# A change to a kernel

A Trainium2 kernel in raw Bass. Each change is traced through the code before it is run; then its result is given, and at the end why.

## The inputs

From the reference program:

~~~python
kernel_name = 'mk_vit_tower_cls_d1_tok_img768_r4_3d304e'
~~~

The reference program's inputs, by name, type and shape:

~~~text
x: float32 [128, 224, 224, 3]
cls_tok: float32 [1, 1, 192]
L0_tok_W: float32 [3840, 192]
L0_tok_b: float32 [192]
L0_attn_Wq: float32 [192, 192]
L0_attn_Wk: float32 [192, 192]
L0_attn_Wv: float32 [192, 192]
L0_attn_Wo: float32 [192, 192]
L0_attn_anchor_w: float32 [6, 32, 6]
L0_attn_anchors: float32 [6, 6]
L0_attn_lam: float32 [6]
L0_ffn_weight_t: int8 [192, 192]
L0_ffn_bias: float32 [192]
~~~

## The kernel

This version passes the check below. Parts that the changes do not touch are left out, as marked.

~~~python
from contextlib import ExitStack
import concourse.bass as bass
from concourse import mybir
F32 = mybir.dt.float32
F32R = mybir.dt.float32r
BF16 = mybir.dt.bfloat16
I8 = mybir.dt.int8
ALU = mybir.AluOpType
ACT = mybir.ActivationFunctionType
AX_X = mybir.AxisListType.X
B, IMG, CH = 128, 224, 3
PT = 16
G = IMG // PT
HR = PT // 2
D = 192
H, HD = 6, 32
HG = H // 2
NTOK = G * G + 1
TP = NTOK + 1
TC = TP // 2
DC = D // 2
DA = 128
DB = D - DA
BIAS_LO = 96
NF = HR * PT
OW = HG * (HD + 1)
EA = 6
LN_EPS = 1e-5
SCALE = HD ** -0.5
ACT_INV = 50.0
EFF = 0.02 * 0.01
MAGIC = 12582912.0
GROUPS = 5
INTERIOR, LEFT, RIGHT = range(3)
Q, K, V, O = range(4)
class At:
    def __init__(self, k, r, mod):
        self.k, self.r, self.mod = k, r, mod
    def plus(self, j):
        return At(self.k, self.r + j, self.mod)
    @property
    def fixed(self):
        return isinstance(self.k, int)
    @property
    def n(self):
        return self.k * self.mod + self.r
    @property
    def slot(self):
        return self.r % self.mod
    def within(self, count):
        return not self.fixed or 0 <= self.n < count
    def reuses(self, slots):
        return not self.fixed or self.n >= slots
    def count(self, per, more):
        return self.k * (self.mod * per) + (self.r * per + more)
    def landed(self, per):
        return (self.k + (self.r // self.mod + 1)) * per
    def before(self, per):
        return (self.k + self.r // self.mod) * per
def vit_block(nc, x, cls_tok, tok_w, tok_b, wq, wk, wv, wo, anchor_w, anchors, lam, ffn_w, ffn_b, out):
    h_dram = nc.dram_tensor("h_scratch", (B, TP, D), F32).ap()
    xn_dram = nc.dram_tensor("xn_scratch", (B, TP, D), F32).ap()
    x_rows = x.rearrange("b (t r) w c -> t b (r w c)", r=PT)
    with ExitStack() as ctx:
        def sb(name, shape, dt=F32, where=ctx):
            return where.enter_context(nc.sbuf_tensor(name, shape, dt))
        def sem(name):
            return ctx.enter_context(nc.semaphore(name))
        banks = [ctx.enter_context(nc.psum_tensor(f"bank{i}", [128, 512], F32)) for i in range(8)]
# ... lines 70 to 76 left out
        ffn_w_bf = sb("ffn_w_bf", [DC, 2, D], BF16)
        ffn_bias = sb("ffn_bias", [TC, D])
        minus_half = sb("minus_half", [128, 16])
        h_t = sb("h_t", [B, 2, G + 1, D])
        xn_t = sb("xn_t", [B, G + 1, D])
        stats = sb("stats", [B, 2, G + 1, 6])
        ln = sb("ln", [B, 2, 8, G + 1])
        with ExitStack() as tokens:
            build_tokens(nc, locals())
        with ExitStack() as attention:
            build_attention(nc, locals())
def norm_factors(nc, link, st, v, half):
    link(nc.gpsimd.tensor_tensor(v[0], st[:, :, 1], st[:, :, 4], ALU.add))
    link(nc.gpsimd.tensor_tensor(v[1], st[:, :, 1], st[:, :, 4], ALU.subtract))
    link(nc.gpsimd.tensor_tensor(v[2], st[:, :, 2], st[:, :, 5], ALU.add))
    link(nc.gpsimd.tensor_tensor(v[3], v[1], v[1], ALU.mult))
    link(nc.gpsimd.tensor_scalar(v[4], v[2], 1.0 / D, LN_EPS, ALU.mult, ALU.add))
    link(nc.gpsimd.tensor_scalar(v[5], v[3], 0.25, 0.0, ALU.mult, ALU.add))
    link(nc.gpsimd.tensor_tensor(v[4], v[4], v[5], ALU.add))
    link(nc.gpsimd.tensor_tensor(v[6], v[4], half, ALU.pow))
    link(nc.gpsimd.tensor_scalar(v[7], v[0], -0.5, 0.0, ALU.mult, ALU.add))
def build_tokens(nc, s):
    (ctx, tokens, sb, sem, banks, ident, wa_hi, wa_lo, wb, wb_key, wo_hi, wo_lo, ffn_w_bf, ffn_bias, minus_half,
     h_dram, xn_dram, x_rows) = (
        s[n] for n in ("ctx", "tokens", "sb", "sem", "banks", "ident", "wa_hi", "wa_lo", "wb", "wb_key", "wo_hi",
                       "wo_lo", "ffn_w_bf", "ffn_bias", "minus_half", "h_dram", "xn_dram", "x_rows"))
    h_t, xn_t, stats, ln = (s[n] for n in ("h_t", "xn_t", "stats", "ln"))
    e_t = sb("e_t", [NF, 2, 2, 3, CH, 2, D], F32R, tokens)
    x_t = sb("x_t", [B, 2, PT * IMG * CH], F32, tokens)
    tok_bias = sb("tok_bias", [B, D], F32, tokens)
    x_landed = [sem(f"x_landed{i}") for i in range(2)]
    w_landed = sem("w_landed")
    small_landed = sem("small_landed")
    biases_landed = sem("biases_landed")
    cls_landed = sem("cls_landed")
    pads_stored = sem("pads_stored")
    zeroed = sem("zeroed")
    zeros_made = sem("zeros_made")
    ident_made = sem("ident_made")
    masks_made = sem("masks_made")
    crops_summed = sem("crops_summed")
    full_made = sem("full_made")
    high_copied = sem("high_copied")
    edge_made = sem("edge_made")
    edge_full = sem("edge_full")
    edge_high = sem("edge_high")
    w_high = sem("w_high")
    bias_step = sem("bias_step")
    prep = sem("prep")
    passed = sem("passed")
    w_turned = sem("w_turned")
    with ExitStack() as setup:
        assert GROUPS * CH == G + 1
        raw = h_t[:].rearrange("p a (g c) d -> p a g (c d)", c=CH)
        w_raw = xn_t[0:DC].rearrange("p j d -> p (j d)")[:, 0:8 * (DA + 2 * DB)].rearrange(
            "p (i a n) -> p i a n", i=4, a=2)
        ffn_raw = sb("ffn_raw", [DC, 2, D], I8, setup)
        aw_row = sb("aw_row", [DB + 1, H, HD, EA], F32, setup)
        an_row = sb("an_row", [DB + 1, H, EA], F32, setup)
        lam_row = sb("lam_row", [DB + 1, H], F32, setup)
        kb_row = sb("kb_row", [DB + 1, H, HD], F32, setup)
        m_right = sb("m_right", [NF, 1], F32, setup)
        m_left = sb("m_left", [NF, 1], F32, setup)
        assert B == NF
        space = x_t[:, 1, 0:17 * CH * D].rearrange("p (j n) -> p j n", n=CH * D)
        sums, edge_sum, edge = space[:, 0:4, :], space[:, 4:8, :], space[:, 8:11, :]
        full = space[:, 11:17, :].rearrange("p (s j) n -> p s j n", s=2)
        SETS = ((0, 0), (0, 1), (1, 0))
        EDGE = (1, 1)
        bias = slice(DB, DB + 1)
        def parts(rh, part, col):
            return (e_t[:, rh, part, col, :, i, :] for i in range(2))
        def colours(ap):
            return ap.rearrange("p (c d) -> p c d", c=CH)
        def by_group(ap):
            return ap.rearrange("p (j g d) -> p g d j", g=2, d=HD)
        def grouped(ap):
            return ap.rearrange("p (g d j) -> p g d j", g=2, d=HD)
        def weight(i, chunk, dst, p0, p1):
            src = banks[i][p0:p1, chunk * D:(chunk + 1) * D]
            dst = dst[p0:p1, i, :]
            return (src, dst) if i == V else (by_group(src), grouped(dst))
        with nc.Block() as block:
            @block.sync
            def _(sp):
                def load(dst, src, landed=small_landed):
                    sp.dma_start(dst, src).then_inc(landed, 16)
                sp.dma_start(raw[:, :, :, :].rearrange("p a g n -> p a (g n)"),
                             s["tok_w"].rearrange("(a p g) d -> p a (g d)", a=2, p=NF)).then_inc(w_landed, 16)
                for i, w in enumerate(("wq", "wk", "wv", "wo")):
                    by_half = s[w].rearrange("(a p) n -> p a n", p=DC)
                    load(w_raw[:, i, :, 0:D], by_half)
                    if i != O:
                        load(w_raw[:, i, :, D:DA + 2 * DB], by_half[:, :, DA:D])
                load(aw_row[bias], s["anchor_w"].rearrange("h d e -> (h d e)").rearrange("(o n) -> o n", o=1))
                load(an_row[bias], s["anchors"].rearrange("h e -> (h e)").rearrange("(o n) -> o n", o=1))
                load(lam_row[bias], s["lam"].rearrange("(o n) -> o n", o=1))
                load(ffn_raw[:].bitcast(mybir.dt.int32), s["ffn_w"].rearrange("(a p) n -> p a n", p=DC))
                sp.dma_start(x_t[:, 0, :], x_rows[0]).then_inc(x_landed[0], 16)
                load(tok_bias[:], s["tok_b"].rearrange("(o n) -> o n", o=1).broadcast_to([B, D]), biases_landed)
                load(ffn_bias[:], s["ffn_b"].rearrange("(o n) -> o n", o=1).broadcast_to([TC, D]), biases_landed)
                sp.wait_ge(biases_landed, 32)
            @block.gpsimd
            def _(pool):
                pool.memset(ident[:], 0.0).then_inc(zeroed, 1)
                pool.wait_ge(zeroed, 1)
                pool.affine_select(out=ident[:], in_=ident[:], compare_op=ALU.not_equal, fill=1.0, base=0,
                                   pattern=[[-1, 128]], channel_multiplier=1).then_inc(ident_made, 1)
                pool.memset(minus_half[:], -0.5).then_inc(ident_made, 1)
                rh, part = EDGE
                w = [raw[:, rh, g, :] for g in range(GROUPS)]
                pool.wait_ge(w_landed, 16)
                pool.wait_ge(masks_made, 2)
                nc.gpsimd.tensor_tensor(edge_sum[:, 0, :], w[0], w[2], ALU.add).then_inc(edge_made, 1)
                nc.gpsimd.tensor_tensor(edge_sum[:, 1, :], w[0], w[4], ALU.add).then_inc(edge_made, 1)
                nc.gpsimd.tensor_scalar(edge_sum[:, 2, :], w[4], m_left[:, 0:1], None, ALU.mult).then_inc(edge_made, 1)
                nc.gpsimd.tensor_scalar(edge_sum[:, 3, :], w[2], m_right[:, 0:1], None, ALU.mult).then_inc(edge_made, 1)
                pool.wait_ge(edge_made, 4)
                for col, (a, b) in ((INTERIOR, (edge_sum[:, 0, :], w[4])),
                                    (LEFT, (edge_sum[:, 0, :], edge_sum[:, 2, :])),
                                    (RIGHT, (edge_sum[:, 1, :], edge_sum[:, 3, :]))):
                    nc.gpsimd.tensor_tensor(edge[:, col, :], a, b, ALU.add).then_inc(edge_full, 1)
                pool.wait_ge(small_landed, 16 * (7 + 4))
                pool.wait_ge(edge_full, 3)
                nc.gpsimd.tensor_tensor(aw_row[bias], aw_row[bias],
                                        an_row[bias].unsqueeze(2).broadcast_to([1, H, HD, EA]), ALU.mult)\
                    .then_inc(bias_step, 1)
                pool.wait_ge(bias_step, 1)
                for col in range(3):
                    hi, lo = parts(rh, part, col)
                    pool.wait_ge(edge_high, col + 1)
                    nc.gpsimd.tensor_tensor(lo, colours(edge[:, col, :]), hi.bitcast(F32), ALU.subtract)\
                        .then_inc(edge_made, 1)
            @block.tensor
            def _(pe):
                pe.wait_ge(ident_made, 2)
                pe.wait_ge(small_landed, 16 * (7 + 4))
                for i in range(4):
                    for ic in range(2):
                        for oc in range(2):
                            rows = slice(ic * DA, (ic + 1) * DA) if i != O else slice(ic * DC, (ic + 1) * DC)
                            last = pe.transpose(banks[i][0:DA if i != O else DC, ic * D + oc * DC:ic * D + (oc + 1) * DC],
                                                w_raw[:, i, oc, rows], ident[0:DC, 0:DC])
                last.then_inc(w_turned, 1)
            @block.scalar
            def _(act):
                def high(src, dst, done, **scale):
                    nc.scalar.activation(dst, src, ACT.Copy, **scale).then_inc(done, 1)
                def high_parts(n):
                    for col in range(3):
                        act.wait_ge(full_made, 3 * n + col + 1)
                        hi, lo = parts(*SETS[n], col)
                        high(colours(full[:, n % 2, col, :]), hi, high_copied)
                act.wait_ge(small_landed, 16 * (7 + 4))
                high(ffn_raw[:], ffn_w_bf[:], w_high)
                act.wait_ge(w_turned, 1)
                for i in (Q, K, V):
                    scale = {"scale": SCALE} if i == K else {}
                    for chunk, dst in enumerate((wa_hi, wb)):
                        high(*weight(i, chunk, dst, 0, DA), w_high, **scale)
                high(banks[O][0:DC, 0:2 * D].rearrange("p (a n) -> p a n", a=2), wo_hi[:], w_high)
                high_parts(0)
                high_parts(1)
                for col in range(3):
                    act.wait_ge(edge_full, col + 1)
                    hi, lo = parts(*EDGE, col)
                    high(colours(edge[:, col, :]), hi, edge_high)
                high_parts(2)
            @block.vector
            def _(dve):
                dve.wait_ge(ident_made, 2)
                diag = ident[:, :].rearrange("p (a b) -> p a b", b=PT)
                for mask, cols in ((m_right, slice(0, HR)), (m_left, slice(HR, PT))):
                    nc.vector.tensor_reduce(out=mask[:], in_=diag[:, :, cols], axis=mybir.AxisListType.XY,
                                            op=ALU.add).then_inc(masks_made, 1)
                dve.wait_ge(masks_made, 2)
                dve.wait_ge(w_landed, 16)
                def complete(n, summed):
                    def add(j, a, b):
                        nc.vector.tensor_tensor(total[j], a, b, ALU.add).then_inc(crops_summed, 1)
                    rh, part = SETS[n]
                    w = [raw[:, rh, g, :] for g in range(GROUPS)]
                    total = [sums[:, j, :] for j in range(4)]
                    left_kept, right_kept = w[1], w[3]
                    if n:
                        dve.wait_ge(full_made, 3 * n)
                    if not part:
                        add(0, w[1], w[2])
                        add(1, w[3], w[4])
                        summed += 2
                        dve.wait_ge(crops_summed, summed)
                        left_kept, right_kept = total[0], total[1]
                    add(2, w[0], left_kept)
                    add(3, w[0], right_kept)
                    summed += 2
                    dve.wait_ge(crops_summed, summed)
                    out = [full[:, n % 2, col, :] for col in range(3)]
                    nc.vector.tensor_tensor(out[INTERIOR], total[2], right_kept, ALU.add).then_inc(full_made, 1)
                    nc.vector.scalar_tensor_tensor(out=out[LEFT], in0=right_kept, scalar=m_left[:, 0:1],
                                                   in1=total[2], op0=ALU.mult, op1=ALU.add).then_inc(full_made, 1)
                    nc.vector.scalar_tensor_tensor(out=out[RIGHT], in0=left_kept, scalar=m_right[:, 0:1],
                                                   in1=total[3], op0=ALU.mult, op1=ALU.add).then_inc(full_made, 1)
                    return summed
                def low_parts(n):
                    for col in range(3):
                        dve.wait_ge(high_copied, 3 * n + col + 1)
                        hi, lo = parts(*SETS[n], col)
                        nc.vector.tensor_tensor(lo, colours(full[:, n % 2, col, :]), hi.bitcast(F32),
                                                ALU.subtract).then_inc(prep, 1)
                def low(dst, src, hi, i):
                    if i == K:
                        ins = nc.vector.scalar_tensor_tensor(out=dst, in0=src, scalar=SCALE, in1=hi.bitcast(F32),
                                                             op0=ALU.mult, op1=ALU.subtract)
# ... lines 290 to 318 left out
                nc.vector.tensor_tensor(grouped(wb_key[BIAS_LO:BIAS_LO + 1, :]), key_bias,
                                        grouped(wb_key[bias, :]).bitcast(F32), ALU.subtract).then_inc(bias_step, 1)
    x_p = sb("x_p", [B, 2, 2, CH, NF], F32, tokens)
    xt_hi = sb("xt_hi", [NF, 2, 6, B], F32R, tokens)
    xt_lo = sb("xt_lo", [NF, 2, 6, B], F32R, tokens)
    low_sum = sb("low_sum", [B, 2, D], F32, tokens)
    reordered = sem("reordered")
# ... lines 326 to 335 left out
    def turned_bank(p, half):
        return banks[2 * p + half]
    def token_bank(p):
        return banks[4 + p]
    def rows(eng, step):
# ... lines 341 to 345 left out
        for t in range(G - 2, G):
            step(At(0, t, 2))
    def kept_rows(t, rh):
        return int(t.fixed and ((rh == 0 and t.n == 0) or (rh == 1 and t.n == G - 1)))
    LN_PER = 10
    with nc.Block() as block:
        @block.sync
        def _(sp):
            def step(t):
                if t.fixed and t.n == 0:
                    return
                if t.fixed and t.n == 1:
                    sp.wait_ge(cls_landed, 16)
                if t.reuses(2):
                    sp.wait_ge(reordered, t.count(G, -G))
                sp.dma_start(x_t[:, t.slot, :], x_rows[t.n]).then_inc(x_landed[t.slot], 16)
            rows(sp, step)
        @block.tensor
        def _(pe):
            def embed(t, j):
                p = j % 2
                pe.wait_ge(hi_made, t.count(G, j + 1))
                pe.wait_ge(lo_made, t.count(G, j + 1))
                if not (t.fixed and t.n == 0 and j < 2):
                    pe.wait_ge(h_made, t.count(G, j - 1))
                col = LEFT if j == 0 else RIGHT if j == G - 1 else INTERIOR
                acc = token_bank(p)
                for c in range(6):
                    rh, ch = c // 3, c % 3
                    e = e_t[:, rh, kept_rows(t, rh), col, ch, :, :]
                    if c < 5:
                        pe.matmul(acc[:, 0:2 * D], xt_hi[:, p, c, :], e.rearrange("p i d -> p (i d)"), start=c == 0,
                                  stop=False)
                    pe.matmul(acc[:, 0:D], xt_lo[:, p, c, :], e[:, 0, :], start=False, stop=False)
                    if c == 5:
                        last = pe.matmul(acc[:, 0:2 * D], xt_hi[:, p, c, :], e.rearrange("p i d -> p (i d)"),
                                         start=False, stop=True)
                last.then_inc(embedded, 1)
            def step(t):
                for j in range(G):
                    p = j % 2
                    pe.wait_ge(reordered, t.count(G, j + 1))
                    if not (t.fixed and t.n == 0 and j < 2):
                        pe.wait_ge(lo_made, t.count(G, j - 1))
                    for c in range(6):
                        rh, ch = c // 3, c % 3
                        last = pe.transpose(turned_bank(p, rh)[:, ch * B:(ch + 1) * B],
                                            x_p[:, p, rh, ch, :], ident[:])
                    last.then_inc(turned, 1)
                    if j > 0:
                        embed(t, j - 1)
                    elif not (t.fixed and t.n == 0):
                        embed(t.plus(-1), G - 1)
                if t.fixed and t.n == G - 1:
                    embed(t, G - 1)
            rows(pe, step)
        @block.scalar
        def _(act):
            def high_part(t, j):
                p = j % 2
                act.wait_ge(turned, t.count(G, j + 1))
                if not (t.fixed and t.n == 0 and j < 2):
                    act.wait_ge(embedded, t.count(G, j - 1))
                for rh in range(2):
                    last = nc.scalar.activation(xt_hi[:, p, 3 * rh:3 * rh + 3, :],
                                                turned_bank(p, rh)[:, 0:3 * B].rearrange("p (c b) -> p c b", b=B),
                                                ACT.Copy)
                last.then_inc(hi_made, 1)
            def step(t):
                act.wait_ge(x_landed[t.slot], t.landed(16))
                pix = x_t[:, t.slot, :].rearrange("b (r g c k) -> b g k r c", r=PT, g=G, c=PT)
                for j in range(G):
                    p = j % 2
                    if not (t.fixed and t.n == 0 and j < 2):
                        act.wait_ge(turned, t.count(G, j - 1))
                    for rh in range(2):
                        last = nc.scalar.activation(x_p[:, p, rh, :, :].rearrange("b k (r c) -> b k r c", c=PT),
                                                    pix[:, j, :, rh * HR:(rh + 1) * HR, :], ACT.Copy)
                    last.then_inc(reordered, 1)
                    if j > 0:
                        high_part(t, j - 1)
                    elif not (t.fixed and t.n == 0):
                        high_part(t.plus(-1), G - 1)
                if t.fixed and t.n == G - 1:
                    high_part(t, G - 1)
            rows(act, step)
        @block.vector
        def _(dve):
            nc.vector.memset(h_t[:, 1, G, :], 0.0).then_inc(zeros_made, 1)
            def token_low(t, j):
                dve.wait_ge(embedded, t.count(G, j + 1))
                nc.vector.tensor_tensor(low_sum[:, j % 2, :], token_bank(j % 2)[:, D:2 * D], tok_bias[:],
                                        ALU.add).then_inc(low_made, 1)
            def token(t, j):
                if j == 0 and not (t.fixed and t.n < 2):
                    dve.wait_ge(h_stored[t.slot], t.before(16))
                    dve.wait_ge(ln_step, t.count(LN_PER, -LN_PER))
                dve.wait_ge(low_made, t.count(G, j + 1))
                nc.vector.tensor_tensor(h_t[:, t.slot, j, :], token_bank(j % 2)[:, 0:D], low_sum[:, j % 2, :],
                                        ALU.add).then_inc(h_made, 1)
            def measure(t, j):
                dve.wait_ge(h_made, t.count(G, j + 1))
                nc.vector.bn_stats(stats[:, t.slot, j, :], h_t[:, t.slot, j, :]).then_inc(stats_made, 1)
            def step(t):
                for j in range(G):
                    p = j % 2
                    if t.fixed and t.n == 0 and j == 2:
                        dve.wait_ge(cls_landed, 16)
                        nc.vector.bn_stats(stats[:, 0, G, :], h_t[:, 0, G, :])
                    dve.wait_ge(hi_made, t.count(G, j + 1))
                    if not (t.fixed and t.n == 0 and j < 2):
                        dve.wait_ge(embedded, t.count(G, j - 1))
                    for rh in range(2):
                        hi = xt_hi[:, p, 3 * rh:3 * rh + 3, :].bitcast(F32)
                        last = nc.vector.tensor_tensor(xt_lo[:, p, 3 * rh:3 * rh + 3, :],
                                                       turned_bank(p, rh)[:, 0:3 * B].rearrange("p (c b) -> p c b", b=B),
                                                       hi, ALU.subtract)
                    last.then_inc(lo_made, 1)
                    if j > 0:
                        token_low(t, j - 1)
                        if j > 1:
                            measure(t, j - 2)
                        token(t, j - 1)
                    elif not (t.fixed and t.n == 0):
                        token_low(t.plus(-1), G - 1)
                        measure(t.plus(-1), G - 2)
                        token(t.plus(-1), G - 1)
                        measure(t.plus(-1), G - 1)
                if t.fixed and t.n == G - 1:
                    token_low(t, G - 1)
                    measure(t, G - 2)
                    token(t, G - 1)
                    measure(t, G - 1)
            rows(dve, step)
        @block.gpsimd
        def _(pool):
            pool.dma_start(h_t[:, 0, G, :], s["cls_tok"][0, 0:1, :].broadcast_to([B, D])).then_inc(cls_landed, 16)
            pool.wait_ge(zeros_made, 1)
            pool.dma_start(h_dram[:, NTOK, :], h_t[:, 1, G, :]).then_inc(pads_stored, 16)
            pool.dma_start(xn_dram[:, NTOK, :], h_t[:, 1, G, :]).then_inc(pads_stored, 16)
            def step(t):
                if t.fixed and t.n == G - 1:
                    return
                first = t.fixed and t.n == 0
                T = G + 1 if first else G
                p = t.slot
                pool.wait_ge(stats_made, t.count(G, G))
                st = stats[:, p, 0:T, :]
                v = [ln[:, p, i, 0:T] for i in range(8)]
                at = [0]
                def link(ins):
                    at[0] += 1
                    ins.then_inc(ln_step, 1)
                    pool.wait_ge(ln_step, t.count(LN_PER, at[0]))
                    pool.sem_inc(passed, 1)
                norm_factors(nc, link, st, v, minus_half[:, 0:T])
                if not first:
                    pool.wait_ge(xn_stored, t.count(16, 16))
                    pool.sem_inc(passed, 1)
                for j in range(T):
                    last = nc.gpsimd.tensor_scalar(xn_t[:, j, :], h_t[:, p, j, :], ln[:, p, 7, j:j + 1],
                                                   ln[:, p, 6, j:j + 1], ALU.add, ALU.mult)
                last.then_inc(ln_step, 1)
                pool.wait_ge(ln_step, t.count(LN_PER, LN_PER))
                pool.sem_inc(passed, 1)
                if first:
                    pool.dma_start(h_dram[:, 0, :], h_t[:, 0, G, :]).then_inc(cls_landed, 16)
                    pool.dma_start(xn_dram[:, 0, :], xn_t[:, G, :]).then_inc(xn_stored, 16)
                at_token = t.n * G + 1
                pool.dma_start(h_dram[:, bass.ds(at_token, G), :], h_t[:, p, 0:G, :]).then_inc(h_stored[p], 16)
                pool.dma_start(xn_dram[:, bass.ds(at_token, G), :], xn_t[:, 0:G, :]).then_inc(xn_stored, 16)
            rows(pool, step)
            pool.wait_ge(pads_stored, 32)
            pool.wait_ge(cls_landed, 32)
            for p in range(2):
                pool.wait_ge(h_stored[p], 16 * (G // 2 - p))
            pool.wait_ge(xn_stored, 16 * G)
def build_attention(nc, s):
# ... lines 524 to 528 left out
    NS = 3
    ST = 3 * HD
    def tile(name, shape, dt=F32):
        return sb(name, shape, dt, attention)
# ... lines 533 to 540 left out
    k_st = tile("k_st", [ST + 2, NS, H, TP], F32R)
    vals = tile("vals", [TC, NS, 2, 2, HG * (OW + HD)])
    neg_max = tile("neg_max", [TC, NS, 2, H])
    max_parts = tile("max_parts", [TC, NS, 2, 2 * H], F32R)
    max_rows = tile("max_rows", [2 * H, NS, TP], F32R)
    probs = tile("probs", [TC, NS, 2, TP])
    o_t = tile("o_t", [OW, NS, 2, TP])
    inv_sum = tile("inv_sum", [TC, NS, 2, H])
    att = tile("att", [TC, NS, 2, D])
# ... lines 550 to 559 left out
    S_BANK, T_BANK, O_BANK, MISC = banks[0:2], banks[2:4], banks[4], banks[5:8]
    def wide(bank, parts):
        return bank[0:parts, 0:2 * TP].rearrange("p (a n) -> p a n", a=2)
    def rows(bank):
        return bank[0:TC, 0:2 * D].rearrange("p (a n) -> p a n", a=2)
# ... lines 565 to 572 left out
    last_row_stored = sem("last_row_stored")
    xt_done, qp_done, kp_done, vp_done, scored, mt_done = map(sem, (
        "xt_done", "qp_done", "kp_done", "vp_done", "scored", "mt_done"))
    st_done, av_done, back_done, at_done, op_done, qt_done, ff_done = map(sem, (
        "st_done", "av_done", "back_done", "at_done", "op_done", "qt_done", "ff_done"))
    xhi_done, qhi_done, khi_done, v_done, exp_done, mrow_done, ot_done, ahi_done, qxt_done = map(sem, (
        "xhi_done", "qhi_done", "khi_done", "v_done", "exp_done", "mrow_done", "ot_done", "ahi_done", "qxt_done"))
    xlo_done, qlo_done, klo_done, max_done, mpart_done, alo_done = map(sem, (
        "xlo_done", "qlo_done", "klo_done", "max_done", "mpart_done", "alo_done"))
    sum_done, norm_done, h1_done, st2_done, quant_done, y_done = map(sem, (
        "sum_done", "norm_done", "h1_done", "st2_done", "quant_done", "y_done"))
    ln2_step, hb_done, passed = sem("ln2_step"), sem("hb_done"), sem("passed2")
    LN2_PER = 11
    LAST = (G - 1) % 2
    def images(eng, step):
        first, last = 2 * NS, B - 2 - NS
        assert (last - first) % NS == 0
        for i in range(-2, first):
            step(At(0, i, NS))
        with eng.Fori(2, last // NS) as k:
            for r in range(NS):
                step(At(k, r, NS))
        for i in range(last, B + 2):
            step(At(0, i, NS))
    with nc.Block() as block:
        @block.sync
        def _(sp):
            def stack(n, dst, row, src):
                sp.dma_start(dst[row * HD:(row + 1) * HD, n.slot, :, :].bitcast(F32), src[:, n.slot, :, :].bitcast(F32))\
                    .then_inc(stacked[n.slot], 16)
            def load_xn(n):
                if n.reuses(NS):
                    sp.wait_ge(xt_done, n.count(1, 1 - NS))
                by_chunk = xn_dram[n.n].rearrange("(c p) d -> p c d", p=TC)
                sp.dma_start(xn_in[:, n.slot, :, 0:D], by_chunk).then_inc(xn_landed[n.slot], 16)
                sp.dma_start(xn_in[:, n.slot, :, D:DA + 2 * DB], by_chunk[:, :, DA:D]).then_inc(xn_landed[n.slot], 16)
            def step(i):
                d, a, b, e, ahead = i.plus(2), i.plus(1), i, i.plus(-2), i.plus(3)
                if i.fixed and i.n == -2:
                    load_xn(d)
                if ahead.within(B):
                    load_xn(ahead)
                if b.within(B):
                    if b.reuses(NS):
                        sp.wait_ge(h1_done, b.count(1, 1 - NS))
                    sp.dma_start(h_in[:, b.slot, :, :], h_dram[b.n].rearrange("(c p) d -> p c d", p=TC))\
                        .then_inc(h_landed[b.slot], 16)
                if d.within(B):
                    if d.reuses(NS):
                        sp.wait_ge(st_done, d.count(H, H - H * NS))
                    sp.wait_ge(qhi_done, d.count(1, 1))
                    stack(d, q_st, 0, q_hi)
                    stack(d, q_st, 1, q_hi)
                    sp.wait_ge(qlo_done, d.count(1, 1))
                    stack(d, q_st, 2, q_lo)
                    sp.wait_ge(khi_done, d.count(1, 1))
                    stack(d, k_st, 0, k_hi)
                    stack(d, k_st, 2, k_hi)
                    sp.wait_ge(klo_done, d.count(1, 1))
                    stack(d, k_st, 1, k_lo)
                if a.within(B):
                    sp.wait_ge(mrow_done, a.count(1, 1))
                    sp.dma_start(q_st[ST:ST + 2, a.slot, :, :].bitcast(F32), max_rows[:, a.slot, :].bitcast(F32)).then_inc(max_landed[a.slot], 16)
                if e.within(B):
                    sp.wait_ge(y_done, e.count(1, 1))
                    sp.dma_start(out[e.n, 0:TC, :], y[:, e.slot, 0, :]).then_inc(y_stored[e.slot], 16)
                    sp.dma_start(out[e.n, TC:NTOK, :], y[0:NTOK - TC, e.slot, 1, :]).then_inc(y_stored[e.slot], 16)
            sp.dma_start(h_dram[:, (G - 1) * G + 1:NTOK, :], h_t[:, LAST, 0:G, :]).then_inc(last_row_stored, 16)
            sp.wait_ge(last_row_xn, G)
            sp.dma_start(xn_dram[:, (G - 1) * G + 1:NTOK, :], xn_t[:, 0:G, :]).then_inc(last_row_stored, 16)
            sp.wait_ge(last_row_stored, 32)
            images(sp, step)
            for n in range(B - NS, B):
                sp.wait_ge(y_stored[n % NS], 32 * (n // NS + 1))
        @block.tensor
        def _(pe):
            def turn(bank, src, n, width):
                for ic in range(2):
                    for c in range(2):
                        last = pe.transpose(bank[0:width, ic * TP + c * TC:ic * TP + (c + 1) * TC],
                                            src[:, n.slot, c, ic * width:(ic + 1) * width], ident[0:TC, 0:TC])
                return last
            def products(n, w, out_cols, tokens):
                rest = wb_key[:, out_cols] if w == K else wb[0:DB, w, out_cols]
                kk = BIAS_LO + 1 if w == K else DB
                xa_hi, xa_lo = x_hi[:, n.slot, 0, tokens], x_lo[:, n.slot, 0, tokens]
                return ((wa_hi[:, w, out_cols], xa_hi), (wa_lo[:, w, out_cols], xa_hi),
                        (wa_hi[:, w, out_cols], xa_lo), (wb[:, w, out_cols], x_hi[:, n.slot, 1, tokens]),
                        (rest, x_lo[0:kk, n.slot, 1, tokens]))
            def project_wide(bank, n, w):
                for g in range(2):
                    pairs = products(n, w, slice(g * DC, (g + 1) * DC), slice(0, TP))
                    for i, (weights, inputs) in enumerate(pairs):
                        last = pe.matmul(bank[0:DC, g * TP:(g + 1) * TP], weights, inputs, start=i == 0,
                                         stop=i == len(pairs) - 1)
                return last
# ... lines 669 to 685 left out
            def score(n, h):
                if h == 0:
                    pe.wait_ge(stacked[n.slot], n.landed(96))
                if n.reuses(1) or h >= 2:
                    pe.wait_ge(max_done, n.count(H, h - 1))
                for c in range(2):
                    last = pe.matmul(S_BANK[h % 2][0:TC, c * TP:(c + 1) * TP],
                                     q_st[0:ST, n.slot, h, c * TC:(c + 1) * TC], k_st[0:ST, n.slot, h, :],
                                     start=True, stop=True)
                last.then_inc(scored, 1)
            def score_t(n, h):
                if h == 0:
                    pe.wait_ge(max_landed[n.slot], n.landed(16))
                if n.reuses(1) or h >= 2:
                    pe.wait_ge(exp_done, n.count(H, h - 1))
                for c in range(2):
                    last = pe.matmul(T_BANK[h % 2][0:TC, c * TP:(c + 1) * TP],
                                     k_st[:, n.slot, h, c * TC:(c + 1) * TC], q_st[:, n.slot, h, :],
                                     start=True, stop=True)
                last.then_inc(st_done, 1)
            def attend(n, h):
                pe.wait_ge(exp_done, n.count(H, h + 1))
                if h == 0:
                    pe.wait_ge(v_done, n.count(1, 1))
                    if n.reuses(1):
                        pe.wait_ge(norm_done, n.count(1, 0))
                g, j = h // HG, h % HG
                for kc in range(2):
                    kk = TC if kc == 0 else NTOK - TC
                    last = pe.matmul(O_BANK[0:OW, g * TP:(g + 1) * TP],
                                     vals[0:kk, n.slot, kc, g, j * OW:(j + 1) * OW],
                                     probs[0:kk, h % NS, kc, :],
                                     start=j == 0 and kc == 0, stop=j == HG - 1 and kc == 1)
                last.then_inc(av_done, 1)
            def turn_back(n):
                pe.wait_ge(ot_done, n.count(1, 1))
                for c in range(2):
                    for g in range(2):
                        last = pe.transpose(O_BANK[0:TC, (2 * c + g) * OW:(2 * c + g + 1) * OW],
                                            o_t[:, n.slot, g, c * TC:(c + 1) * TC], ident[0:OW, 0:OW])
                last.then_inc(back_done, 1)
            def step(i):
                d, a, b, c, e = (i.plus(j) for j in (2, 1, 0, -1, -2))
                has_d, has_a, has_b, has_c, has_e = (n.within(B) for n in (d, a, b, c, e))
                if has_d:
                    pe.wait_ge(xn_landed[d.slot], d.landed(32))
                    if d.reuses(1):
                        pe.wait_ge(khi_done, d.count(1, 0))
                        pe.wait_ge(klo_done, d.count(1, 0))
                    turn(MISC[0], xn_in, d, DA).then_inc(xt_done, 1)
                if has_a:
                    score(a, 0)
                    score(a, 1)
                if has_c:
                    turn_back(c)
                if has_b:
                    score_t(b, 0)
                if has_a:
                    if e.plus(-1).within(B):
                        pe.wait_ge(y_done, e.count(1, 0))
                    project_values(MISC[1], a).then_inc(vp_done, 1)
                    score(a, 2)
                if has_b:
                    score_t(b, 1)
                if has_c:
                    pe.wait_ge(norm_done, c.count(1, 1))
                    if has_b:
                        pe.wait_ge(mrow_done, b.count(1, 1))
                    turn(MISC[2], att, c, DC).then_inc(at_done, 1)
                if has_a:
                    score(a, 3)
                if has_b:
                    attend(b, 0)
                if has_a:
                    score(a, 4)
                if has_d:
                    pe.wait_ge(xhi_done, d.count(1, 1))
                    pe.wait_ge(xlo_done, d.count(1, 1))
                    project_wide(MISC[0], d, Q).then_inc(qp_done, 1)
                if has_e:
                    pe.wait_ge(quant_done, e.count(2, 2))
                    if has_a:
                        pe.wait_ge(v_done, a.count(1, 1))
                    turn(MISC[1], qx, e, DC).then_inc(qt_done, 1)
                if has_b:
                    score_t(b, 2)
                if has_a:
                    score(a, 5)
                if has_b:
                    attend(b, 1)
                    score_t(b, 3)
                if has_e:
                    pe.wait_ge(qxt_done, e.count(1, 1))
                    for cc in range(2):
                        for ic in range(2):
                            last = pe.matmul(MISC[1][0:TC, cc * D:(cc + 1) * D],
                                             qx_t[:, e.slot, ic, cc * TC:(cc + 1) * TC], ffn_w_bf[:, ic, :],
                                             start=ic == 0, stop=ic == 1)
                    last.then_inc(ff_done, 1)
                if has_d:
                    pe.wait_ge(qhi_done, d.count(1, 1))
                    pe.wait_ge(qlo_done, d.count(1, 1))
                    project_wide(MISC[0], d, K).then_inc(kp_done, 1)
                if has_c:
                    pe.wait_ge(ahi_done, c.count(1, 1))
                    pe.wait_ge(alo_done, c.count(1, 1))
                    project_output(MISC[2], c).then_inc(op_done, 1)
                if has_b:
                    score_t(b, 4)
                    attend(b, 2)
                    score_t(b, 5)
                if has_a:
                    pe.wait_ge(mpart_done, a.count(2, 2))
                    if has_c:
                        pe.wait_ge(h1_done, c.count(1, 1))
                    for cc in range(2):
                        last = pe.transpose(MISC[2][0:2 * H, cc * TC:(cc + 1) * TC],
                                            max_parts[:, a.slot, cc, :].bitcast(F32), ident[0:TC, 0:TC])
                    last.then_inc(mt_done, 1)
                if has_b:
                    attend(b, 3)
                    attend(b, 4)
                    attend(b, 5)
            pe.wait_ge(consts, 6)
            images(pe, step)
        @block.scalar
        def _(act):
            def copy(dst, src, done, **affine):
                nc.scalar.activation(dst, src, ACT.Copy, **affine).then_inc(done, 1)
            def exps(n, h):
                act.wait_ge(st_done, n.count(H, h + 1))
                if n.reuses(1) or h >= NS:
                    act.wait_ge(av_done, n.count(H, h + 1 - NS))
                nc.scalar.activation(probs[:, h % NS, :, :], wide(T_BANK[h % 2], TC), ACT.Exp).then_inc(exp_done, 1)
            def step(i):
                d, a, b, c, e = (i.plus(j) for j in (2, 1, 0, -1, -2))
                has_d, has_a, has_b, has_c, has_e = (n.within(B) for n in (d, a, b, c, e))
                if has_c:
                    act.wait_ge(av_done, c.count(H, H))
                    if c.reuses(NS):
                        act.wait_ge(back_done, c.count(1, 1 - NS))
                    copy(o_t[:, c.slot, :, :], wide(O_BANK, OW), ot_done)
                if has_d:
                    act.wait_ge(xt_done, d.count(1, 1))
                    if d.reuses(NS):
                        act.wait_ge(vp_done, d.count(1, 1 - NS))
                    copy(x_hi[:, d.slot, :, :], wide(MISC[0], DA), xhi_done)
                if has_b:
                    exps(b, 0)
                if has_a:
                    act.wait_ge(vp_done, a.count(1, 1))
                    if a.reuses(NS):
                        act.wait_ge(av_done, a.count(H, H - H * NS))
                    for cc in range(2):
                        last = nc.scalar.activation(
                            vals[:, a.slot, cc, :, :].rearrange("p g (j w) -> p g j w", j=HG)[:, :, :, 0:HD],
                            MISC[1][0:TC, cc * D:(cc + 1) * D].rearrange("p (g j d) -> p g j d", g=2, j=HG), ACT.Copy)
                    last.then_inc(v_done, 1)
                if has_b:
                    exps(b, 1)
                if has_c:
                    act.wait_ge(at_done, c.count(1, 1))
                    if c.reuses(NS):
                        act.wait_ge(op_done, c.count(1, 1 - NS))
                    copy(a_hi[:, c.slot, :, :], wide(MISC[2], DC), ahi_done)
                if has_d:
                    act.wait_ge(qp_done, d.count(1, 1))
                    if d.reuses(NS):
                        act.wait_ge(stacked[d.slot], d.before(96))
                    copy(q_hi[:, d.slot, :, :], wide(MISC[0], DC), qhi_done)
                if has_e:
                    act.wait_ge(qt_done, e.count(1, 1))
                    if e.reuses(NS):
                        act.wait_ge(ff_done, e.count(1, 1 - NS))
                    copy(qx_t[:, e.slot, :, :], wide(MISC[1], DC), qxt_done, bias=-MAGIC)
                if has_b:
                    exps(b, 2)
                    exps(b, 3)
                if has_d:
                    act.wait_ge(kp_done, d.count(1, 1))
                    copy(k_hi[:, d.slot, :, :], wide(MISC[0], DC), khi_done)
                if has_b:
                    exps(b, 4)
                    exps(b, 5)
                if has_a:
                    act.wait_ge(mt_done, a.count(1, 1))
                    if a.reuses(NS):
                        act.wait_ge(max_landed[a.slot], a.before(16))
                    copy(max_rows[:, a.slot, :], MISC[2][0:2 * H, 0:TP], mrow_done)
            images(act, step)
        @block.vector
        def _(dve):
            def low_part(dst, bank, hi, done):
                nc.vector.tensor_tensor(dst, wide(bank, DC), hi.bitcast(F32), ALU.subtract).then_inc(done, 1)
            def maxima(n, h):
                dve.wait_ge(scored, n.count(H, h + 1))
                if h == 0 and n.reuses(NS):
                    dve.wait_ge(mpart_done, n.count(2, 2 - 2 * NS))
                nc.vector.tensor_reduce(out=neg_max[:, n.slot, :, h], in_=wide(S_BANK[h % 2], TC)[:, :, 0:NTOK],
                                        axis=AX_X, op=ALU.max, negate=True).then_inc(max_done, 1)
            def step(i):
                d, a, b, c, e = (i.plus(j) for j in (2, 1, 0, -1, -2))
                has_d, has_a, has_b, has_c, has_e = (n.within(B) for n in (d, a, b, c, e))
                if has_a:
                    maxima(a, 0)
                if has_c:
                    dve.wait_ge(back_done, c.count(1, 1))
                    heads = O_BANK[0:TC, 0:4 * OW].rearrange("p (q w) -> p q w", q=4)
                    inv = inv_sum[:, c.slot, :, :].rearrange("p c (g j) -> p (c g) j", j=HG)
                    nc.vector.reciprocal(inv, heads[:, :, HG * HD:OW]).then_inc(sum_done, 1)
                    dve.wait_ge(sum_done, c.count(1, 1))
                    if c.reuses(NS):
                        dve.wait_ge(at_done, c.count(1, 1 - NS))
                    nc.vector.tensor_tensor(att[:, c.slot, :, :].rearrange("p c (g j d) -> p (c g) j d", g=2, j=HG),
                                            heads[:, :, 0:HG * HD].rearrange("p q (j d) -> p q j d", j=HG),
                                            inv.unsqueeze(3).broadcast_to([TC, 4, HG, HD]),
                                            ALU.mult).then_inc(norm_done, 1)
                if has_a:
                    maxima(a, 1)
                    maxima(a, 2)
                if has_d:
                    dve.wait_ge(xhi_done, d.count(1, 1))
                    if d.reuses(NS):
                        dve.wait_ge(vp_done, d.count(1, 1 - NS))
                    for ic, rows_in in enumerate((DA, DB)):
                        last = nc.vector.tensor_tensor(x_lo[0:rows_in, d.slot, ic, :], wide(MISC[0], rows_in)[:, ic, :],
                                                       x_hi[0:rows_in, d.slot, ic, :].bitcast(F32), ALU.subtract)
                    last.then_inc(xlo_done, 1)
# ... lines 914 to 923 left out
                if has_c:
                    dve.wait_ge(ahi_done, c.count(1, 1))
                    if c.reuses(NS):
                        dve.wait_ge(op_done, c.count(1, 1 - NS))
                    low_part(a_lo[:, c.slot, :, :], MISC[2], a_hi[:, c.slot, :, :], alo_done)
                if has_a:
                    maxima(a, 4)
                if has_d:
                    dve.wait_ge(qhi_done, d.count(1, 1))
                    if d.reuses(NS):
                        dve.wait_ge(stacked[d.slot], d.before(96))
                    low_part(q_lo[:, d.slot, :, :], MISC[0], q_hi[:, d.slot, :, :], qlo_done)
                if has_a:
                    maxima(a, 5)
                    dve.wait_ge(max_done, a.count(H, H))
                    if a.reuses(NS):
                        dve.wait_ge(mt_done, a.count(1, 1 - NS))
                    nc.vector.tensor_copy(max_parts[:, a.slot, :, 0:H], neg_max[:, a.slot, :, :])                        .then_inc(mpart_done, 1)
# ... lines 942 to 944 left out
                if has_e:
                    dve.wait_ge(ff_done, e.count(1, 1))
                    dve.wait_ge(hb_done, e.count(1, 1))
                    if e.reuses(NS):
                        dve.wait_ge(y_stored[e.slot], e.before(32))
                    nc.vector.scalar_tensor_tensor(out=y[:, e.slot, :, :], in0=rows(MISC[1]), scalar=EFF,
                                                   in1=hb[:, e.slot, :, :], op0=ALU.mult, op1=ALU.add)                        .then_inc(y_done, 1)
                if has_d:
                    dve.wait_ge(khi_done, d.count(1, 1))
                    low_part(k_lo[:, d.slot, :, :], MISC[0], k_hi[:, d.slot, :, :], klo_done)
                if has_c:
                    dve.wait_ge(op_done, c.count(1, 1))
                    dve.wait_ge(h_landed[c.slot], c.landed(16))
                    if c.reuses(NS):
                        dve.wait_ge(hb_done, c.count(1, 1 - NS))
                    nc.vector.tensor_tensor(h1[:, c.slot, :, :], rows(MISC[2]), h_in[:, c.slot, :, :],
                                            ALU.add).then_inc(h1_done, 1)
                    dve.wait_ge(h1_done, c.count(1, 1))
# ... lines 963 to 966 left out
            dve.wait_ge(consts, 1)
            for j in range(HG):
                col = j * OW + HG * HD + j
                nc.vector.memset(vals[:, :, :, :, col:col + 1], 1.0).then_inc(consts, 1)
            dve.wait_ge(last_row_ln, 9)
# ... lines 972 to 978 left out
        def _(pool):
            def step(i):
                c = i.plus(-1)
                if not c.within(B):
                    return
                pool.wait_ge(st2_done, c.count(1, 1))
                st = st2[:, c.slot, :, :]
                v = [ln2[:, c.slot, j, :] for j in range(9)]
                at = [0]
                def link(ins):
                    at[0] += 1
                    ins.then_inc(ln2_step, 1)
                    pool.wait_ge(ln2_step, c.count(LN2_PER, at[0]))
                    pool.sem_inc(passed, 1)
                norm_factors(nc, link, st, v, minus_half[0:TC, 0:2])
                if c.reuses(NS):
                    pool.wait_ge(qt_done, c.count(1, 1 - NS))
                    pool.sem_inc(passed, 1)
                for cc in range(2):
                    nc.gpsimd.tensor_scalar(qx[:, c.slot, cc, :], h1[:, c.slot, cc, :], v[7][:, cc:cc + 1],
                                            v[6][:, cc:cc + 1], ALU.add, ALU.mult).then_inc(ln2_step, 1)
                if c.reuses(NS):
                    pool.wait_ge(y_done, c.count(1, 1 - NS))
                nc.gpsimd.tensor_tensor(hb[:, c.slot, :, :], h1[:, c.slot, :, :],
                                        ffn_bias[:].unsqueeze(1).broadcast_to([TC, 2, D]), ALU.add).then_inc(hb_done, 1)
            made = [0]
            def link_last(ins):
                made[0] += 1
                ins.then_inc(last_row_ln, 1)
                pool.wait_ge(last_row_ln, made[0])
            norm_factors(nc, link_last, stats[:, LAST, 0:G, :], [ln[:, LAST, i, 0:G] for i in range(8)],
                         minus_half[:, 0:G])
            images(pool, step)
_INS = ["x", "cls_tok", "L0_tok_W", "L0_tok_b", "L0_attn_Wq", "L0_attn_Wk", "L0_attn_Wv", "L0_attn_Wo",
        "L0_attn_anchor_w", "L0_attn_anchors", "L0_attn_lam", "L0_ffn_weight_t", "L0_ffn_bias"]
_OUTS = [((B, NTOK, D), "float32")]
def kernel(**inputs):
# ... lines 1016 to 1021 left out
    for name in _INS:
# ... lines 1023 to 1026 left out
        args.append(nc.dram_tensor(f"in_{name}_dram", a.shape, _mybir.dt.from_np(a.dtype), kind="ExternalInput").ap())
    for i, (shape, dtype) in enumerate(_OUTS):
        dt = _mybir.dt.from_np(_np.dtype(dtype))
        args.append(nc.dram_tensor(f"out_{i}_dram", shape, dt, kind="ExternalOutput").ap())
# ... lines 1031 to 1034 left out
~~~

## The check

Each version is built for the chip and then run in the instruction-level simulator with its race detector on. The run must end, and the outputs must be finite and agree with the reference within bounds. A version can fail by a data race, a semaphore race, a deadlock, NaN or inf, wrong values, a read of memory that it has not written, or a refusal by the build. The simulator fills memory that was never written with NaN and refuses most reads of bytes that still belong to an earlier tile. The race detector takes semaphore waits and drains, with what follows from them, as order. Queue order serves between TensorE's matmuls and transposes, except in the row-tile case below; on another engine it does not order a compute instruction's write after an earlier compute instruction's read, whatever the distance. It also counts as data races, when nothing orders them, two engines on one PSUM bank and 32-partition quadrant, reads included; two matmuls from different row tiles of one tiling mode into one bank and quadrant; and two Pool instructions in which different Q7 cores both read or both write the same 16 partitions, the cores being counted from each operand's start partition. A wait on an engine's compute instruction covers its earlier compute instructions. Most reads of SBUF or PSUM bytes last written under another tensor's name are refused, padding included.

## Change 1, to the kernel above

~~~diff
--- before.py
+++ after.py
@@ -718,7 +718,7 @@
                                      start=j == 0 and kc == 0, stop=j == HG - 1 and kc == 1)
                 last.then_inc(av_done, 1)
             def turn_back(n):
-                pe.wait_ge(ot_done, n.count(1, 1))
+                pe.wait_ge(ot_done, n.count(2, 2))
                 for c in range(2):
                     for g in range(2):
                         last = pe.transpose(O_BANK[0:TC, (2 * c + g) * OW:(2 * c + g + 1) * OW],
@@ -774,6 +774,10 @@
                 if has_b:
                     attend(b, 1)
                     score_t(b, 3)
+                if has_d:
+                    pe.wait_ge(qhi_done, d.count(1, 1))
+                    pe.wait_ge(qlo_done, d.count(1, 1))
+                    project_wide(MISC[0], d, K).then_inc(kp_done, 1)
                 if has_e:
                     pe.wait_ge(qxt_done, e.count(1, 1))
                     for cc in range(2):
@@ -782,10 +786,6 @@
                                              qx_t[:, e.slot, ic, cc * TC:(cc + 1) * TC], ffn_w_bf[:, ic, :],
                                              start=ic == 0, stop=ic == 1)
                     last.then_inc(ff_done, 1)
-                if has_d:
-                    pe.wait_ge(qhi_done, d.count(1, 1))
-                    pe.wait_ge(qlo_done, d.count(1, 1))
-                    project_wide(MISC[0], d, K).then_inc(kp_done, 1)
                 if has_c:
                     pe.wait_ge(ahi_done, c.count(1, 1))
                     pe.wait_ge(alo_done, c.count(1, 1))
@@ -822,9 +822,7 @@
                 has_d, has_a, has_b, has_c, has_e = (n.within(B) for n in (d, a, b, c, e))
                 if has_c:
                     act.wait_ge(av_done, c.count(H, H))
-                    if c.reuses(NS):
-                        act.wait_ge(back_done, c.count(1, 1 - NS))
-                    copy(o_t[:, c.slot, :, :], wide(O_BANK, OW), ot_done)
+                    copy(o_t[:, c.slot, 1, :], wide(O_BANK, OW)[:, 1, :], ot_done)
                 if has_d:
                     act.wait_ge(xt_done, d.count(1, 1))
                     if d.reuses(NS):
@@ -872,6 +870,11 @@
                     if a.reuses(NS):
                         act.wait_ge(max_landed[a.slot], a.before(16))
                     copy(max_rows[:, a.slot, :], MISC[2][0:2 * H, 0:TP], mrow_done)
+                if has_b:
+                    act.wait_ge(av_done, b.count(H, HG))
+                    if b.reuses(NS):
+                        act.wait_ge(back_done, b.count(1, 1 - NS))
+                    copy(o_t[:, b.slot, 0, :], wide(O_BANK, OW)[:, 0, :], ot_done)
             images(act, step)
         @block.vector
         def _(dve):
~~~

### Trace

1. The diff, hunk by hunk.
- Hunk 1: `turn_back(n)` waits for `ot_done` at `n.count(2, 2)` = 2n+2 instead of n+1.
- Hunks 2 and 3: the `has_d` block with `project_wide(MISC[0], d, K)` and its waits on `qhi_done` and `qlo_done` moves ahead of the `has_e` feed-forward matmuls into `MISC[1]`. It touches `kp_done`, `ff_done` and `qxt_done`.
- Hunk 4: the ScalarE copy at the head of the step covers only `o_t[:, c.slot, 1, :]`, from `O_BANK` columns TP to 2·TP. The `back_done` wait is removed there.
- Hunk 5: a new ScalarE copy at the end of the step reads `O_BANK` columns 0 to TP into `o_t[:, b.slot, 0, :]`, after `av_done` at `b.count(H, HG)` and `back_done` at `b.count(1, 1 - NS)`. It also increments `ot_done`.

2. Numbers. G = 14, NTOK = 197, TP = 198, TC = 99, OW = 99, H = 6, HG = 3, NS = 3. `count(per, more)` equals n·per + more. `O_BANK` is `banks[4]`; both halves (columns 0–197 and 198–395) lie inside its 512 columns, on partitions 0–98, so quadrants 0 to 3.

3. Does `ot_done` still add up? In ScalarE order, image n gets its group-0 copy at the end of step n (b = n) and its group-1 copy at the head of step n+1 (c = n). Image 0 gives counts 1 and 2, image 1 gives 3 and 4, image 127 gives 255 and 256. `turn_back(n)` runs in step n+1 and waits for 2n+2: 2, 4, …, 256. The counts match, and both halves of the slot are written under `o_t` before the transposes read them.

4. Does dropping the `back_done` wait in hunk 4 let the group-1 copy overwrite slot n%3 before `turn_back(n-3)` has read it? The group-0 copy of the same image is earlier on the ScalarE queue and waits for `back_done` ≥ n−2, which is the increment of `turn_back(n-3)`. That wait precedes the group-1 copy, so the reuse is ordered.

5. Can hunk 5 deadlock? It waits for `av_done` ≥ 6b+3, that is `attend(b, 2)`. That call stands in the TensorE step before the `mt_done` transposes, which ScalarE has already awaited when `has_a` holds. `attend(b, 3)` to `attend(b, 5)` need `exp_done` up to 6b+6, and `exps(b, 5)` is issued before the new copy. No cycle forms.

6. Does the moved K projection create a cycle or an early write? It waits for `qhi_done` ≥ d+1 and `qlo_done` ≥ d+1. The `q_hi` copy comes before the `qx_t` copy on ScalarE. On VectorE the `q_lo` `low_part` comes before the `ff_done` wait, so it does not depend on the matmuls that now follow. VectorE lines 914 to 923 are left out. In the old order the feed-forward matmuls came first, so a wait on `ff_done` in those lines would matter; the printed lines show none. The write to `MISC[0]` keeps both reader waits, and `MISC[1]` keeps `qxt_done`.

7. Is the new read of `O_BANK` kept apart from TensorE's later writes to that bank? After the `mt_done` transposes TensorE issues `attend(b, 3)`, `attend(b, 4)` and `attend(b, 5)`. With g = h // HG = 1 they write `O_BANK[0:OW, g * TP:(g + 1) * TP]`, columns 198–395 on partitions 0–98.
- Their only wait is `pe.wait_ge(exp_done, n.count(H, h + 1))`; the `v_done` and `norm_done` waits apply at h == 0 only. All `exps(b, ·)` precede the new copy on ScalarE, so these waits put nothing after the copy.
- The copy waits for `mt_done` (through the `max_rows` copy), for `av_done` ≥ 6b+3 and for `back_done` ≥ b−2. All three are incremented by TensorE instructions issued before `attend(b, 3)`, so the copy is not ordered after those matmuls either.
- The first TensorE wait on this copy is `ot_done` in `turn_back(b)`, one step later.

8. First occurrence: step i = 0, b = 0. The copy waits for `av_done` ≥ 3 and `mt_done` ≥ 2, `reuses(NS)` is false, and it reads bank 4 while `attend(0, 3)` to `attend(0, 5)` write bank 4 unordered. The same holds for b = 64 (wait 387) and b = 127 (wait 765). The columns are disjoint, but the Trainium skill, page PSUM — Partial Sum Buffer, states that two engines on one bank and quadrant collide even at different addresses, and that the guard must be by bank and quadrant. The check counts this as a data race.

9. Remaining places. The slices `wide(O_BANK, OW)[:, 0, :]` and `[:, 1, :]` are [99, 198] fp32, matching `o_t[:, slot, g, :]`, and ScalarE may read PSUM. The group-1 copy waits for `av_done` ≥ 6c+6, after all writes. VectorE's read of `O_BANK` for image b−1 is ordered before `attend(b, 0)` by `norm_done`, hence before the new copy. Group 0 is complete after `attend(b, 2)`, and the `start` of `attend(b, 3)` clears bits, not data, so the values would be right.

10. Weighing. Counts, slot reuse and the moved projection close. The missing order in steps 7 and 8 exists on every schedule and arises at image 0. The forecast is a data race on PSUM bank 4 between the new ScalarE copy and the group-1 `attend` matmuls.

Verdict before the run: it fails with a data race (chance of passing: 3 in 100).

### Result

The version failed with a data race.

~~~text
PsumBankConflict: PSUM bank conflict (core 0): Activation READ(bank4) and the earlier PE WRITE(bank4) both use PSUM bank 4, partitions 0-31, and nothing orders them: the earlier instruction is PE instruction #3686 and engine Activation is only synchronized with PE instructions through #3682.
Prior Instruction I-4782 :  PE Matmult out=[dt.float32@bank4_set+198:[[512, 99], [1, 198]]] in=[dt.float32@probs_set+594:[[1188, 98], [1, 198]], dt.float32@vals_set+1278:[[4716, 98], [1, 99]]] start_tensor_calc=False stop_tensor_calc=False tile_size=(128, 128) tile_position=(0, 0)  update:S[av_done]++1
Current Instruction I-6683 : ACT Activation wait:S[av_done]>=3 out=[dt.float32@o_t_set:[[1188, 99], [1, 198]]] in=[dt.float32@bank4_set:[[512, 99], [1, 198]], 0, 1, 0] func=ActivationFunctionType.Copy  update:S[ot_done]++1
~~~

## Trying a fix

Steps 7 and 8 already found this fault. Current I-6683 is the new group-0 ScalarE copy of `bank4` (`av_done` >= 3); prior I-4782, PE #3686 at offset 198, is a group-1 `attend` matmul, while Activation is synchronized only through #3682. `attend(n, HG)` has to wait for that copy.

~~~diff
--- before.py
+++ after.py
@@ -710,4 +710,6 @@
                     if n.reuses(1):
                         pe.wait_ge(norm_done, n.count(1, 0))
+                if h == HG:
+                    pe.wait_ge(ot_done, n.count(2, 1))
                 g, j = h // HG, h % HG
                 for kc in range(2):
~~~

Image n's group-0 copy brings `ot_done` to 2n+1, so every group-1 write follows its read. The copy's own PE waits, and those of ScalarE work before it, concern instructions issued before `attend(n, 3)`, so no cycle appears. The increment to 2n+2 needs `av_done` 6n+6 and so follows the new wait. The moved K projection, beside left-out VectorE lines, is the remaining risk; it looks small. Chance of passing: 92 in 100.

The patched version passed the check.

The run confirms that the wait for `ot_done` at `n.count(2, 1)` orders the group-1 matmuls after the early copy, without a deadlock; the patched version was not run on a chip. It cures the fault and keeps both half copies. It gives up the overlap of the early copy with `attend(n, 3)` to `attend(n, 5)`. The moved K projection passed with it.

## Why change 1 failed

The rule comes from the check and the message: two engines on one PSUM bank and quadrant must be ordered, disjoint columns included. A chip would be harmed where the two overlap in time (not run): a collision raises an error, and colliding readers mostly get wrong data.

Before the change, the one ScalarE copy of the bank waited for `av_done` at `c.count(H, H)`, after all six `attend` calls of the image.

The trace in hindsight. Steps 7 and 8 decided it, with the right cause and the right image.

Step 9's "the values would be right" is false for a chip where the copy and the matmuls overlap in time. The accumulation bits do no harm, but the PSUM page reports wrong data for readers that collide with another engine on the bank and quadrant.

Step 6 rested partly on left-out VectorE lines. The patched version keeps the moved K projection and passed, so with the added wait that move brought neither a deadlock nor a race that the check sees.

To carry over. When a PSUM evacuation is split so that part of a bank is read early, check that the read is ordered against every remaining access by another engine to the same bank and quadrant, the matmuls still to come and reads included. Disjoint columns do not separate the two engines.
